# A change to a kernel

A Trainium2 kernel in raw Bass. Each change is traced through the code before it is run; then its result is given, and at the end why.

## The inputs

The reference program's inputs, by name, type and shape:

~~~text
x: float32 [128, 32, 256]
itok_B_1_198: int32 [128]
itok_Bx257_0_4111: int32 [128, 257]
itok_B_37_3939: int32 [128]
L0_cond_weights: float32 [200, 32, 32]
L1_cond_Wq: float32 [256, 256]
L1_cond_Wk: float32 [128, 256]
L1_cond_Wv: float32 [128, 256]
L1_cond_Wo: float32 [256, 256]
L1_cond_q_norm_scale: float32 [32]
L1_cond_k_norm_scale: float32 [32]
L1_cond_k_blocks: float32 [4112, 4, 16, 32]
L1_cond_v_blocks: float32 [4112, 4, 16, 32]
~~~

## The kernel

This version passes the check below. Parts that the changes do not touch are left out, as marked.

~~~python
import numpy as np
import concourse.bass as bass
from concourse import mybir
from contextlib import ExitStack
F32 = mybir.dt.float32
I32 = mybir.dt.int32
ALU = mybir.AluOpType
ACT = mybir.ActivationFunctionType
AX = mybir.AxisListType
P = 128
B, T, D = 128, 32, 256
H, G, HD = 8, 4, 32
H2 = H // G
HALF = HD // 2
BLOCK, WINDOW = 16, 128
NBLK = 257
CACHE = 16 * NBLK
CONDS = 200
EPS = 1e-6
THETA = 10000.0
SCALE = 256.0 ** (-0.5)
BW = G * BLOCK * HD
TOK = G * HD
TPS = P // T
NT = B // TPS
NG = NT // 2
SLOTS = 11
PADDED = 16
BACK = WINDOW // BLOCK
WR = 3
KEYS = SLOTS * BLOCK
CH = KEYS // 2
NW = WR * B
SPREAD = (0, 2, 1)
ORDER = (2, 0, 1)
SKIP = 65536.0
BIG = float(2.0 ** 100)
HUGE = 3.0e38
TWO_PI_A, TWO_PI_B = 6.28125, 0.0019350051879882812
TWO_PI_C = float(2 * np.pi - TWO_PI_A - TWO_PI_B)
ROUND = float(1.5 * 2 ** 23)
PI_IN = 3.1415925
def constants():
# ... lines 44 to 46 left out
    row = lambda a: np.tile(np.asarray(a, np.float64).reshape(1, -1), (P, 1))
    parts = {
        "ident": np.eye(P),
        "ones": np.ones((P, P)),
        "same_quadrant": (p[:, None] // T == p[None, :] // T),
        "token_of_seq": (p[:, None] % TPS == p[None, :] // T),
        "seq_of_slot": (p[:, None] % (2 * TPS) == row(np.arange(8))[:1] % 2 * TPS + row(np.arange(8))[:1] // 2),
        "in_group": (p[:, None] // 8 == np.arange(NG)[None, :]),
        "in_tile": (p[:, None] // TPS == np.arange(NT)[None, :]),
        "eye_t": (p[:, None] % T == np.arange(HD)[None, :]),
        "t": (p % T)[:, None],
# ... lines 58 to 67 left out
    at, n = {}, 0
    for name, a in parts.items():
        at[name] = (n, a.shape[1])
        n += a.shape[1]
    return np.concatenate([a.astype(np.float32) for a in parts.values()], axis=1), at
def build(nc, at, x, cond, table, kv_lens, l0_w, wq, wk, wv, wo, q_scale, k_scale, k_blocks, v_blocks, consts, out):
    with ExitStack() as ctx:
        def sb(name, cols, dt=F32):
            return ctx.enter_context(nc.sbuf_tensor(name, [P, cols], dt))
        def sem(name):
            return ctx.enter_context(nc.semaphore(name))
        l0_rows = nc.dram_tensor("l0_rows", (B, T * HD), F32, kind="Internal").ap()
        new_kv = nc.dram_tensor("new_kv", (B * T, 2 * TOK), F32, kind="Internal").ap()
        upd = [nc.dram_tensor(n, (NW, BW), F32, kind="Internal").ap() for n in ("updated_k", "updated_v")]
        X = sb("x_res", NT * D)
        Q = sb("q_rows", NT * D)
        CST = sb("consts", consts.shape[1])
        WO_T = sb("wo_t", H2 * D)
        WQ_T = sb("wq_t", 2 * D)[:, :]
        RSTD_Q = sb("rstd_q", NT * H)
        ROWS = sb("rows", NW + B)[:, :]
        small = sb("small", 520)
        ints = sb("ints", 120, I32)
        ARENA = sb("arena", 31744)
        def c(name, a=0, b=None):
            s, n = at[name]
            return CST[:, s + a:s + (n if b is None else b)]
# ... lines 95 to 97 left out
        def cut(n):
            s = used[0]
            used[0] += n
            return small[:, s:s + n]
# ... lines 102 to 111 left out
        def icut(n):
            s = n_cols[0]
            n_cols[0] += n
            return ints[:, s:s + n]
# ... lines 116 to 118 left out
        def region(s, n):
            return ARENA[:, s:s + n]
        BASE = [[region(4096 * j + 2048 * kv, BW) for kv in range(2)] for j in range(WR)]
        W_RAW = region(8192, 1536).rearrange("p (o d) -> p o d", d=D)
        TBL_I = ARENA[:, 9728:9728 + NBLK].bitcast(I32)
        TBL = region(9728 + NBLK, NBLK)
        ANG = [region(10242 + 512 * i, NT * HALF) for i in range(3)]
        R0 = 12288
        MERGE = [region(R0 + 4096 * j, BLOCK * 2 * TOK) for j in range(WR)]
        ROW = region(R0, NT * 2 * TOK).rearrange("p (j c) -> p j c", c=2 * TOK)
        A1 = R0 + 8192
        L0_W = region(A1, NT * HD).rearrange("p (j d) -> p j d", d=HD)
        W_DIAG = [region(A1 + 1024 + P * i, P) for i in range(8)]
        W_DIAG4 = [region(A1 + 1024 + 512 * i, 512).rearrange("p (j s d) -> p j s d", j=4, s=TPS) for i in range(2)]
        W_KV = region(A1 + 2048, 2 * D).rearrange("p (c n) -> p c n", c=2)
        X1S = [region(A1 + 2560 + D * i, D) for i in range(2)]
        X1T = [region(A1 + 3072 + D * i, D) for i in range(2)]
        SQ, TA, TB = (region(24576 + 1024 * i, 1024) for i in range(3))
        DIAG = SQ[:, 0:512]
        JUNK = [region(25600 + 2 * B * i, 2 * B) for i in range(8)]
        TABS = [region(27648 + 1024 * i, NT * HD).rearrange("p (j d) -> p j d", d=HD) for i in range(4)]
        COS_Q, SIN_Q, COS_K, SIN_K = TABS
        SS_K, SD_K = RSTD_Q[:, 0:NT * G], RSTD_Q[:, NT * G:2 * NT * G]
        def spare(at_, n):
            return Q[:, T * HD + at_:T * HD + at_ + n]
        MATCHES = spare(0, SLOTS * NW)
        CAND = spare(0, BLOCK * 2 * B).rearrange("p (o j b) -> p o j b", j=2, b=B)
        COVERS = spare(4224, BLOCK * B).rearrange("p (o b) -> p o b", b=B)
        EQ = spare(4224, WR * NW)
        SAME = [region(25600 + NW * i, NW) for i in range(2)]
        SAME_W = [region(25600 + NW * (2 + i), NW) for i in range(2)]
        LHS = [region(29696 + P * i, P) for i in range(2)]
        CODE = spare(4224 + 2048, WR * B)
        XQS = sb("xq_now", D)[:, :]
        XQT = [sb(f"xq_turned{i}", D)[:, :] for i in range(2)]
        KG = [region(8192, BW), region(20480, BW)]
        VG = [region(10240, BW), region(22528, BW)]
        KT = [region(12288, BW), region(4096, BW)]
        VT = [region(14336, BW), region(6144, BW)]
        PR = [region(H * KEYS * i, H * KEYS).rearrange("p (h k) -> p h k", k=KEYS) for i in range(2)]
        PT = [region(16384 + 2048 * i, 2048) for i in range(2)]
        QD = [region(24576 + 1024 * i, 1024).rearrange("p (h n) -> p h n", n=P) for i in range(2)]
        VR = [region(26624 + 1024 * i, 1024) for i in range(2)]
        AT = [region(28672 + D * i, D) for i in range(2)]
        R32 = [region(29184 + D * i, D) for i in range(2)]
        Y = [region(29696 + D * i, D) for i in range(2)]
        QS = [region(30208 + D * i, D) for i in range(2)]
        RB = region(30720, D)
        MASK = [region(30976 + KEYS * i, KEYS) for i in range(2)]
        LOWER = region(31328, KEYS)
        NMAX = [region(31504 + H * i, H) for i in range(2)]
        SUMS = [region(31520 + H * i, H) for i in range(2)]
        PS = [ctx.enter_context(nc.psum_tensor(f"bank{i}", [P, 512], F32)) for i in range(8)]
        S_BANK = ((0, 1, 2, 0), (1, 2, 0, 1))
        S_AGO = ((2, 2, 5, 3), (3, 3, 3, 3))
        O_PS, R_PS, Y_PS = PS[6][:, 0:D], PS[7][:, 0:D], PS[7][:, D:2 * D]
        consts_in, ints_in, w_in, wo_in, gain_in, l0_got, l0_kept, l0_first_in, l0_in = (sem(n) for n in (
            "consts_in", "ints_in", "w_in", "wo_in", "gain_in", "l0_got", "l0_kept", "l0_first_in", "l0_in"))
        x_first_in, x_in, cond_in = sem("x_first_in"), sem("x_in"), sem("cond_in")
        dve_step = sem("dve_step")
        spread_rhs, spread_ps, diag_set, rows_ps, rows_set = (sem(n) for n in (
            "spread_rhs", "spread_ps", "diag_set", "rows_ps", "rows_set"))
        win_set, base_set, lhs_set, idx_ps, idx_set = (sem(n) for n in (
            "win_set", "base_set", "lhs_set", "idx_ps", "idx_set"))
        turned, kept_w, angles, sines, cosines, gains, tables_q, tables_k = (sem(n) for n in (
            "turned", "kept_w", "angles", "sines", "cosines", "gains", "tables_q", "tables_k"))
        l0_w_set, w_diag_set, l0_done, x1s_set, x1_kept, x1_turned, x1t_set, kv_done, kv_kept = (sem(n) for n in (
            "l0_w_set", "w_diag_set", "l0_done", "x1s_set", "x1_kept", "x1_turned", "x1t_set", "kv_done", "kv_kept"))
        k_squared, k_summed, k_root, k_inverted, k_scaled_pool, k_scaled, kv_stored = (sem(n) for n in (
            "k_squared", "k_summed", "k_root", "k_inverted", "k_scaled_pool", "k_scaled", "kv_stored"))
        xq_set, xq_turned, xqt_set, q_done, q_kept = (sem(n) for n in (
            "xq_set", "xq_turned", "xqt_set", "q_done", "q_kept"))
        base_in = [sem(f"base_in{j}") for j in range(WR)]
        won_in = [sem(f"won_in{j}") for j in range(WR)]
        laid_k, laid_v, merged_k, merged_v = (sem(n) for n in (
            "laid_k", "laid_v", "merged_k", "merged_v"))
        laid_first, merged_last = sem("laid_first"), sem("merged_last")
        upd_k_stored, upd_v_stored = ([sem(f"upd_{kv}_stored{j}") for j in range(WR)] for kv in "kv")
        q_squared, q_summed, q_root, q_rstd = (sem(n) for n in ("q_squared", "q_summed", "q_root", "q_rstd"))
        k_in = [sem(f"k_in{i}") for i in range(2)]
        v_in = [sem(f"v_in{i}") for i in range(2)]
        kt_set, vt_set, q_scaled, qd_set, mask_set = (sem(n) for n in (
            "kt_set", "vt_set", "q_scaled", "qd_set", "mask_set"))
        scored, masked, probs, p_turned, p_kept, v_turned, v_kept = (sem(n) for n in (
            "scored", "masked", "probs", "p_turned", "p_kept", "v_turned", "v_kept"))
        inverted, r_set, r_spread, r_kept, summed_o, o_scaled, y_done, y_set = (sem(n) for n in (
            "inverted", "r_set", "r_spread", "r_kept", "summed_o", "o_scaled", "y_done", "y_set"))
        y_sent = [sem(f"y_sent{i}") for i in range(2)]
        KEY_CHUNKS = ((0, 8), (8, 16), (16, 24), (24, 28), (28, NT))
        KC = len(KEY_CHUNKS)
        ROOTS = [slice(G * KEY_CHUNKS[a][0], G * KEY_CHUNKS[b - 1][1]) for a, b in ((0, 2), (2, KC - 1), (KC - 1, KC))]
        QC, QN = 8, NT // 8
        def table_parts(cos_tab, sin_tab, g0):
            sin, cos = (a.rearrange("p (j f) -> p j f", f=HALF) for a in (ANG[1], ANG[2]))
            return [(tab[:, :, HALF * half:HALF * (half + 1)], trig,
                     qk_gain[:, g0 + g:g0 + g + HALF].unsqueeze(1).to_broadcast([P, NT, HALF]))
                    for tab, half, trig, g in ((cos_tab, 0, cos, 0), (cos_tab, 1, cos, HALF),
                                               (sin_tab, 0, sin, HD + HALF), (sin_tab, 1, sin, 0))]
        def lay(copy, merge, base, kv, done, *more):
            copy(merge.rearrange("p (o c) -> p o c", o=BLOCK)[:, :, TOK * kv:TOK * (kv + 1)]
                 .rearrange("p o (g d) -> p g o d", g=G),
                 base[kv].rearrange("p (g o d) -> p g o d", g=G, o=BLOCK), *more).then_inc(done, 1)
        def lay_back(copy, base, merge, kv, done, *more):
            copy(base[kv].rearrange("p (g o d) -> p g o d", g=G, o=BLOCK),
                 merge.rearrange("p (o c) -> p o c", o=BLOCK)[:, :, TOK * kv:TOK * (kv + 1)]
                 .rearrange("p o (g d) -> p g o d", g=G), *more).then_inc(done, 1)
        def keys_of_chunk(n):
            a, b = KEY_CHUNKS[n]
            return ROW[:, a:b, 0:TOK]
        def chunk_flat(buf, n):
            a, b = KEY_CHUNKS[n]
            return buf[:, 0:(b - a) * TOK].rearrange("p (j c) -> p j c", c=TOK)
        def chunk_of(buf, n):
            a, b = KEY_CHUNKS[n]
            return buf[:, 0:(b - a) * TOK].rearrange("p (j g d) -> p j g d", g=G, d=HD)
        def scale_keys(engine, n, done):
            a, b = KEY_CHUNKS[n]
            k4 = keys_of_chunk(n).rearrange("p j (g d) -> p j g d", d=HD)
            engine.tensor_tensor(k4, k4, SD_K[:, G * a:G * b].rearrange("p (j g) -> p j g", g=G)
                                 .unsqueeze(3).to_broadcast([P, b - a, G, HD]), ALU.mult).then_inc(done, 1)
        block = ctx.enter_context(nc.Block())
        @block.sync
        def _(sp):
# ... lines 242 to 249 left out
            sp.dma_start(l0_rows, Q[:, 0:T * HD]).then_inc(l0_kept, 16)
            x_tiles = x.rearrange("(j s) c t -> (s c) j t", s=TPS)
            def load_x(n):
                sp.dma_start(x3[:, 8 * n:8 * n + 8, :], x_tiles[:, 8 * n:8 * n + 8, :]).then_inc(x_in if n else x_first_in, 16)
            load_x(0)
            sp.wait_ge(l0_kept, 16)
            l0_tiles = l0_rows.rearrange("(j s) (c d) -> (s c) j d", s=TPS, d=HD)
            sp.dma_start(L0_W[:, 0:8, :], l0_tiles[:, 0:8, :]).then_inc(l0_first_in, 16)
            sp.dma_start(L0_W[:, 8:NT, :], l0_tiles[:, 8:NT, :]).then_inc(l0_in, 16)
            sp.dma_start(qk_gain[:, 0:HD], q_scale.rearrange("(o d) -> o d", o=1).to_broadcast([P, HD])).then_inc(gain_in, 16)
            sp.dma_start(qk_gain[:, 2 * HD:3 * HD], k_scale.rearrange("(o d) -> o d", o=1).to_broadcast([P, HD])).then_inc(gain_in, 16)
            for o in range(2):
                for e in range(H2):
# ... lines 263 to 267 left out
            def store_new(n, c0, c1):
                a, b = KEY_CHUNKS[n]
                sp.dma_start(new_rows[:, a:b, c0:c1], ROW[:, a:b, c0:c1]).then_inc(kv_stored, 16)
            def store_values(n):
                sp.wait_ge(kv_kept, KEY_CHUNKS[n][1])
                store_new(n, TOK, 2 * TOK)
# ... lines 274 to 282 left out
            for i, j in enumerate(ORDER):
# ... lines 284 to 292 left out
                sp.dma_start(upd[1][P * j:P * (j + 1), :], BASE[j][1]).then_inc(upd_v_stored[j], 16)
            out_tiles = out.rearrange("(j s) c t -> j (s c) t", s=TPS)
            with sp.Fori(0, NG) as g:
                for b2 in range(2):
# ... lines 297 to 302 left out
        def _(pool):
# ... lines 304 to 309 left out
            def add_eye(n):
                if n == 1:
                    pool.wait_ge(l0_in, 16)
                pool.tensor_tensor(L0_W[:, 8 * n:8 * n + 8, :], L0_W[:, 8 * n:8 * n + 8, :],
                                   c("eye_t").unsqueeze(1).to_broadcast([P, 8, HD]), ALU.add).then_inc(l0_w_set, 1)
                pool.wait_ge(l0_w_set, n + 1)
            def w_diag(q):
                if q >= 2:
                    pool.wait_ge(l0_done, 4 * (q - 1))
                wide = [P, 4, TPS, HD]
                pool.tensor_tensor(W_DIAG4[q % 2], L0_W[:, 4 * q:4 * q + 4, :].unsqueeze(2).to_broadcast(wide),
                                   c("same_quadrant").rearrange("p (s d) -> p s d", s=TPS).unsqueeze(1).to_broadcast(wide),
                                   ALU.mult).then_inc(w_diag_set, 1)
            def table_q(n):
                pool.tensor_tensor(*table_parts(COS_Q, SIN_Q, 0)[n], ALU.mult).then_inc(tables_q, 1)
            def key_squares(n):
                k = keys_of_chunk(n)
                pool.wait_ge(kv_kept, KEY_CHUNKS[n][1])
                if n:
                    pool.wait_ge(k_summed, n)
                pool.tensor_tensor(chunk_flat(SQ, n), k, k, ALU.mult).then_inc(k_squared, 1)
            def get_base(j):
                for kv, cache in enumerate((k_blocks, v_blocks)):
                    pool.indirect_dma_start(BASE[j][kv], None, cache.rearrange("n g o d -> n (g o d)"),
                                            bass.IndirectOffsetOnAxis(base_idx[:, j:j + 1], 0),
                                            bounds_check=CACHE - 1, oob_is_err=False).then_inc(base_in[j], 16)
# ... lines 336 to 360 left out
            def gather_cache(g, buf, got, cache):
                pool.indirect_dma_start(buf[g % 2], None, cache.rearrange("n g o d -> n (g o d)"),
                                        bass.IndirectOffsetOnAxis(idx_cache[:, g:g + 1], 0),
                                        bounds_check=CACHE - 1, oob_is_err=False).then_inc(got[g % 2], 16)
            keys, values = (KG, k_in, k_blocks, upd[0]), (VG, v_in, v_blocks, upd[1])
            pool.wait_ge(win_set, 1)
            pool.wait_ge(kv_stored, 16 * 2 * KC)
            for i, j in enumerate(ORDER):
                if i:
                    pool.wait_ge(laid_k, i)
                    pool.wait_ge(laid_v, i)
                else:
                    pool.wait_ge(laid_first, 2)
                for o in range(BLOCK):
                    pool.indirect_dma_start(MERGE[j][:, 2 * TOK * o:2 * TOK * (o + 1)], None, new_kv,
                                            bass.IndirectOffsetOnAxis(win_idx[:, BLOCK * j + o:BLOCK * j + o + 1], 0),
                                            bounds_check=B * T - 1, oob_is_err=False).then_inc(won_in[j], 16)
                if i >= 1:
                    if i == 1:
                        pool.wait_ge(idx_set, 2)
                        pool.wait_ge(upd_k_stored[ORDER[0]], 16)
                        pool.wait_ge(upd_v_stored[ORDER[0]], 16)
                    gather_cache(i - 1, *keys[:3])
                    gather_cache(i - 1, *values[:3])
            def gather_new(g, buf, got, new):
                pool.wait_ge(got[g % 2], 32 * (g // 2) + 16)
                pool.indirect_dma_start(buf[g % 2], None, new,
                                        bass.IndirectOffsetOnAxis(idx_upd[:, g:g + 1], 0),
                                        bounds_check=NW - 1, oob_is_err=False).then_inc(got[g % 2], 16)
            def scale_q(n):
                pool.tensor_tensor(QS[n % 2].rearrange("p (h d) -> p h d", d=HD),
                                   q3[:, n, :].rearrange("p (h d) -> p h d", d=HD),
                                   RSTD_Q[:, H * n:H * (n + 1)].unsqueeze(2).to_broadcast([P, H, HD]),
                                   ALU.mult).then_inc(q_scaled, 1)
            pool.wait_ge(q_rstd, QC)
            scale_q(0)
            scale_q(1)
            for g in range(2):
                for what, stored in ((keys, upd_k_stored), (values, upd_v_stored)):
                    if g == 0:
                        for j in range(WR):
                            pool.wait_ge(stored[j], 16)
                    gather_new(g, what[0], what[1], what[3])
            def asked(n):
                return n // 2 + 2, (keys, values)[n % 2]
            for n in range(NT - 2):
                if n >= 2:
                    g, (buf, got, cache, new) = asked(n - 2)
                    if g < NG:
                        gather_new(g, buf, got, new)
                g, (buf, got, cache, new) = asked(n)
                if g < NG:
                    if n % 2 == 0:
                        pool.wait_ge(kt_set, n + 2)
                    else:
                        pool.wait_ge(vt_set, n + 1)
                    gather_cache(g, buf, got, cache)
                pool.wait_ge(qd_set, n + 1)
                scale_q(n + 2)
        @block.vector
        def _(dve):
            steps = [0]
            def link(ins):
                steps[0] += 1
                ins.then_inc(dve_step, 1)
                dve.wait_ge(dve_step, steps[0])
            dve.wait_ge(ints_in, 32)
            link(dve.tensor_scalar(a_i, kv_i, 4, None, ALU.arith_shift_right))
            dve.tensor_copy(kv_f, kv_i).then_inc(dve_step, 1)
            dve.tensor_copy(TBL, TBL_I).then_inc(dve_step, 1)
            steps[0] += 2
            link(dve.tensor_copy(a_f, a_i))
            dve.wait_ge(consts_in, 16)
            dve.tensor_scalar(by_tile[:, 0:NT], c("in_tile"), kv_f, None, ALU.mult).then_inc(spread_rhs, 1)
            dve.tensor_scalar(by_tile[:, NT:2 * NT], c("in_tile"), a_f, None, ALU.mult).then_inc(spread_rhs, 1)
            link(dve.scalar_tensor_tensor(r_f, a_f, -float(BLOCK), kv_f, ALU.mult, ALU.add))
            link(dve.tensor_scalar(slot_no, c("slot"), a_f, -float(BACK), ALU.add, ALU.add))
            link(dve.tensor_scalar(slot_no, slot_no, 0.0, float(NBLK - 1), ALU.max, ALU.min))
            link(dve.memset(blk, SKIP))
            for s in range(SLOTS):
                dve.scalar_tensor_tensor(MATCHES[:, NBLK * s:NBLK * (s + 1)], c("column"), slot_no[:, s:s + 1], TBL,
                                         ALU.is_equal, ALU.mult, accum_out=blk[:, s:s + 1]).then_inc(dve_step, 1)
            steps[0] += SLOTS
            dve.wait_ge(dve_step, steps[0])
            for j in range(WR):
                dve.tensor_scalar(DIAG[:, B * j:B * (j + 1)], c("ident"), blk[:, BACK + SPREAD[j]:BACK + SPREAD[j] + 1], None,
                                  ALU.mult).then_inc(diag_set, 1)
            dve.tensor_scalar(DIAG[:, NW:NW + B], c("ident"), r_f, None, ALU.mult).then_inc(diag_set, 1)
            dve.tensor_copy(base_idx, blk[:, BACK:BACK + WR]).then_inc(base_set, 1)
            dve.wait_ge(spread_ps, 1)
            link(dve.tensor_scalar(pos, PS[6][:, 0:NT], c("t"), None, ALU.add))
            link(dve.scalar_tensor_tensor(hi, PS[6][:, NT:2 * NT], -float(BLOCK), pos, ALU.mult, ALU.add))
# ... lines 453 to 457 left out
            grid = lambda a: a.rearrange("p (j f) -> p j f", f=HALF)
            link(dve.tensor_tensor(grid(a0), pos.unsqueeze(2).to_broadcast([P, NT, HALF]),
                                   c("inv_freq").unsqueeze(1).to_broadcast([P, NT, HALF]), ALU.mult))
            link(dve.tensor_scalar(a1, a0, float(1 / (2 * np.pi)), ROUND, ALU.mult, ALU.add))
            link(dve.tensor_scalar(a1, a1, ROUND, None, ALU.subtract))
# ... lines 463 to 479 left out
            codes = [CODE[:, B * j:B * (j + 1)] for j in range(WR)]
            dve.tensor_tensor(COVERS, c("off").unsqueeze(2).to_broadcast(per_off),
                              r_row.unsqueeze(1).to_broadcast(per_off), ALU.is_ge).then_inc(dve_step, 1)
            steps[0] += 1
            link(dve.tensor_tensor(codes[0], c("first_code"), r_row, ALU.subtract))
# ... lines 485 to 487 left out
            dve.wait_ge(dve_step, steps[0])
            dve.tensor_tensor(CAND[:, :, 0, :], COVERS, codes[0].unsqueeze(1).to_broadcast(per_off), ALU.mult).then_inc(dve_step, 1)
            steps[0] += 1
            link(dve.scalar_tensor_tensor(CAND[:, :, 1, :], COVERS, 0.0, codes[2].unsqueeze(1).to_broadcast(per_off),
                                          ALU.is_equal, ALU.mult))
            for j in range(WR):
# ... lines 494 to 498 left out
            def last_writer(n, same, codes_, to):
                if n >= len(JUNK):
                    dve.wait_ge(dve_step, first + n - len(JUNK) + 1)
                dve.tensor_tensor_reduce(out=JUNK[n % len(JUNK)][:, 0:codes_.shape[-1]], in0=same, in1=codes_, scale=1.0,
                                         scalar=0.0, op0=ALU.mult, op1=ALU.max, accum_out=to).then_inc(dve_step, 1)
# ... lines 504 to 511 left out
            won3 = won.rearrange("p (j o) -> p j o", o=BLOCK)
            link(dve.tensor_tensor(won3, won3, won_whole.unsqueeze(2).to_broadcast([P, WR, BLOCK]), ALU.max))
            nobody = JUNK[0][:, 0:WR * BLOCK]
            link(dve.tensor_scalar(nobody, won, 0.0, SKIP, ALU.is_equal, ALU.mult))
            link(dve.tensor_tensor(won3, won3, c("off").unsqueeze(1).to_broadcast([P, WR, BLOCK]), ALU.add))
            dve.scalar_tensor_tensor(win_idx, won, -float(BLOCK + 1), nobody, ALU.add, ALU.add).then_inc(win_set, 1)
            dve.wait_ge(win_set, 1)
            def invert_roots(n):
                dve.wait_ge(k_root, n + 1)
                dve.reciprocal(SD_K[:, ROOTS[n]], SD_K[:, ROOTS[n]]).then_inc(k_inverted, 1)
            for n, (a, b) in enumerate(KEY_CHUNKS):
# ... lines 523 to 526 left out
                dve.wait_ge(kv_kept, b)
                dve.tensor_tensor(ta, k4, COS_K[:, a:b, :].unsqueeze(2).to_broadcast([P, b - a, G, HD]),
                                  ALU.mult).then_inc(dve_step, 1)
                for half in range(2):
                    dve.tensor_tensor(tb[:, :, :, HALF * half:HALF * (half + 1)],
                                      k4[:, :, :, HALF * (1 - half):HALF * (2 - half)],
                                      SIN_K[:, a:b, HALF * half:HALF * (half + 1)].unsqueeze(2)
                                      .to_broadcast([P, b - a, G, HALF]), ALU.mult).then_inc(dve_step, 1)
                steps[0] += 3
                dve.wait_ge(k_squared, n + 1)
                dve.tensor_reduce(SS_K[:, G * a:G * b], SQ[:, 0:(b - a) * TOK].rearrange("p (h d) -> p h d", d=HD), AX.X,
                                  ALU.add).then_inc(k_summed, 1)
                dve.wait_ge(dve_step, steps[0])
                link(dve.tensor_tensor(k4, ta, tb, ALU.add))
            invert_roots(1)
            dve.wait_ge(k_inverted, 2)
            for n in range(2, KC - 1):
                scale_keys(dve, n, k_scaled)
            invert_roots(2)
            dve.wait_ge(k_inverted, 3)
            scale_keys(dve, KC - 1, k_scaled)
            for s in range(SLOTS):
                same = SAME[s % 2]
                link(dve.tensor_scalar(same, ROWS[:, 0:NW], blk[:, s:s + 1], None, ALU.is_equal))
                dve.tensor_tensor_reduce(out=SAME_W[s % 2], in0=same, in1=c("writer"), scale=1.0, scalar=0.0,
                                         op0=ALU.mult, op1=ALU.max, accum_out=match[:, s:s + 1]).then_inc(dve_step, 1)
                steps[0] += 1
            dve.wait_ge(dve_step, steps[0])
            link(dve.tensor_scalar(miss, match, 0.0, SKIP, ALU.is_gt, ALU.mult))
            link(dve.tensor_tensor(blk[:, 0:SLOTS], blk[:, 0:SLOTS], miss, ALU.add))
            lhs = [a.rearrange("p (s k) -> p s k", k=PADDED) for a in LHS]
            place = c("seq_of_slot").unsqueeze(2).to_broadcast([P, 8, PADDED])
            link(dve.tensor_tensor(lhs[0], blk.unsqueeze(1).to_broadcast([P, 8, PADDED]), place, ALU.mult))
            link(dve.tensor_scalar(miss, match, 0.0, SKIP, ALU.is_equal, ALU.mult))
            link(dve.scalar_tensor_tensor(blk[:, 0:SLOTS], match, -1.0, miss, ALU.add, ALU.add))
            dve.tensor_tensor(lhs[1], blk.unsqueeze(1).to_broadcast([P, 8, PADDED]), place, ALU.mult).then_inc(lhs_set, 1)
            unit = dve.alloc_register("units_scored")
            dve.reg_mov(unit, 0)
            def spread_q(n, b2):
                dve.wait_ge(q_scaled, n + 1)
                for rg in range(TPS):
                    ins = dve.transpose(QD[b2][T * rg:T * (rg + 1), :, T * rg:T * (rg + 1)],
                                        QS[b2][T * rg:T * (rg + 1), :].rearrange("p (h d) -> p h d", d=HD))
                ins.then_inc(qd_set, 1)
            def mask_lower(n):
                dve.tensor_scalar(LOWER, c("neg_dist"), lo[:, bass.ds(n, 1)], 0.0, ALU.add, ALU.max).then_inc(mask_set, 1)
            def mask(n, b2):
                dve.wait_ge(mask_set, 2 * n + 1)
                dve.scalar_tensor_tensor(MASK[b2], c("dist"), hi[:, bass.ds(n, 1)], LOWER, ALU.subtract, ALU.max).then_inc(mask_set, 1)
            base = steps[0]
            def rotate_q(n):
                tiles = bass.ds(QN * n, QN)
                qt = q3[:, tiles, :].rearrange("p j (h d) -> p j h d", d=HD)
                ta, tb = (a.rearrange("p (j h d) -> p j h d", j=QN, h=H) for a in (TA, TB))
                wide = [P, QN, H, HD]
                dve.wait_ge(q_squared, n + 1)
                dve.tensor_reduce(ss, SQ.rearrange("p (h d) -> p h d", d=HD), AX.X, ALU.add).then_inc(q_summed, 1)
                dve.tensor_tensor(ta, qt, COS_Q[:, tiles, :].unsqueeze(2).to_broadcast(wide), ALU.mult).then_inc(dve_step, 1)
                for half in range(2):
                    dve.tensor_tensor(tb[:, :, :, HALF * half:HALF * (half + 1)],
                                      qt[:, :, :, HALF * (1 - half):HALF * (2 - half)],
                                      SIN_Q[:, tiles, HALF * half:HALF * (half + 1)].unsqueeze(2).to_broadcast([P, QN, H, HALF]),
                                      ALU.mult).then_inc(dve_step, 1)
                dve.wait_ge(dve_step, base + 4 * n + 3)
                dve.tensor_tensor(qt, ta, tb, ALU.add).then_inc(dve_step, 1)
                dve.wait_ge(q_root, n + 1)
                dve.reciprocal(RSTD_Q[:, bass.ds(QN * H * n, QN * H)], sd).then_inc(q_rstd, 1)
                dve.wait_ge(dve_step, base + 4 * n + 4)
            dve.wait_ge(tables_q, 4)
            dve.wait_ge(kv_stored, 16 * 2 * KC)
            for j in ORDER[1:]:
                dve.wait_ge(base_in[j], 32)
                lay(dve.tensor_copy, MERGE[j], BASE[j], 1, laid_v)
            def merge_v(j):
                dve.wait_ge(won_in[j], 16 * BLOCK)
                lay_back(dve.tensor_copy, BASE[j], MERGE[j], 1, merged_v)
            for (a, b), j in zip(((0, 2), (2, 5), (5, QC)), ORDER):
                with dve.Fori(a, b) as n:
                    rotate_q(n)
                if a == 0:
                    dve.wait_ge(idx_ps, 1)
                    dve.tensor_copy(idx_cache, PS[6][:, 0:NG]).then_inc(idx_set, 1)
                    dve.tensor_copy(idx_upd, PS[6][:, NG:2 * NG]).then_inc(idx_set, 1)
                if b < QC:
                    merge_v(j)
                else:
                    steps[0] = base + 4 * QC
                    for b2 in range(2):
                        link(dve.memset(QD[b2], 0.0))
                    mask_lower(0)
                    mask(0, 0)
                    spread_q(0, 0)
            def turn(buf, turned, got, done, g, p, half):
                dve.wait_ge(got[p], 16 * (g - p) + 32)
                cols = slice(BW // 2 * half, BW // 2 * (half + 1))
                dve.transpose(turned[p][:, cols].rearrange("p (g k o) -> p g o k", g=G // 2, o=BLOCK),
                              buf[p][:, cols].rearrange("p (g o d) -> p g o d", g=G // 2, d=HD)).then_inc(done, 1)
            def lower(n, b2, g):
                dve.wait_ge(mask_set, 2 * n + 2)
                dve.reg_add(unit, unit, 1)
                dve.wait_ge(merged_v, WR - 1)
                dve.wait_ge(scored, unit)
                for h2 in range(H2):
                    h = H2 * g + h2
                    dve.tensor_tensor_reduce(out=PR[b2][:, h, :], in0=PS[S_BANK[b2][g]][:, KEYS * h2:KEYS * (h2 + 1)],
                                             in1=MASK[b2], scale=1.0, scalar=HUGE, op0=ALU.add, op1=ALU.min,
                                             accum_out=NMAX[b2][:, h:h + 1]).then_inc(masked, 1)
            def invert(n, b2):
                dve.wait_ge(probs, 8 * n + 8)
                dve.reciprocal(SUMS[b2], SUMS[b2]).then_inc(inverted, 1)
            def repeat_r(n, b2):
                dve.wait_ge(inverted, n + 1)
                dve.tensor_copy(R32[b2].rearrange("p (e g d) -> p e g d", e=H2, g=G),
                                SUMS[b2].rearrange("p (g e) -> p e g", e=H2).unsqueeze(3)
                                .to_broadcast([P, H2, G, HD])).then_inc(r_set, 1)
            def scale_o(n, b2):
                dve.wait_ge(summed_o, n + 1)
                dve.wait_ge(r_kept, n + 1)
                dve.tensor_tensor(AT[b2], O_PS, RB, ALU.mult).then_inc(o_scaled, 1)
            def add_res(n, b2, sent):
                dve.wait_ge(y_done, n + 1)
                if sent is not None:
                    dve.wait_ge(y_sent[b2], sent)
                dve.tensor_tensor(Y[b2], Y_PS, X[:, bass.ds(D * n, D)], ALU.add).then_inc(y_set, 1)
            def stage(n, m, i):
                b2, p, loop = m % 2, m // 2 % 2, not isinstance(n, int)
                new, prev, old = loop or n < NT, loop or 1 <= n <= NT, loop or 2 <= n < NT + 2
                g = 2 * i + p
                more = loop or (new and (b2 == 0 or g + 1 < NG))
                if new:
                    lower(n, b2, 0)
                if loop or n >= 3:
                    sent = 16 * (g - 2 if b2 == 0 else g - 1)
                    add_res(n - 3, 1 - b2, sent if loop or n >= 5 else None)
                if loop or n + 1 < NT:
                    mask_lower(n + 1)
                    spread_q(n + 1, 1 - b2)
                if new:
                    lower(n, b2, 1)
                if prev:
                    invert(n - 1, 1 - b2)
                if loop or n + 1 < NT:
                    mask(n + 1, 1 - b2)
                if prev:
                    repeat_r(n - 1, 1 - b2)
                turn_args = ((VG, VT, v_in, vt_set, g, p), (KG, KT, k_in, kt_set, g + 1, 1 - p))[b2]
                if more:
                    turn(*turn_args, 0)
                if new:
                    lower(n, b2, 2)
                if old:
                    scale_o(n - 2, b2)
                if new:
                    lower(n, b2, 3)
                if more:
                    turn(*turn_args, 1)
            for half in range(2):
                turn(KG, KT, k_in, kt_set, 0, 0, half)
            for n in range(4):
                stage(n, n, 0)
            with dve.Fori(1, NT // 4 - 1) as i:
                for m in range(4):
                    stage(4 * i + m, m, i)
            for n in range(NT - 4, NT + 3):
                stage(n, n % 4, n // 4)
        @block.scalar
        def _(act):
            act.wait_ge(rows_ps, 1)
            act.activation(ROWS, PS[7][:, :], ACT.Copy).then_inc(rows_set, 1)
            for half in range(2):
# ... lines 697 to 702 left out
            def stage_x1(j, slot):
                act.wait_ge(l0_done, j + 1)
                act.activation(X1S[slot], PS[slot][:, 0:D], ACT.Copy).then_inc(x1s_set, 1)
            def keep_x1(j, slot):
                act.activation(X[:, bass.ds(D * j, D)], PS[slot][:, 0:D], ACT.Copy).then_inc(x1_kept, 1)
            def turned_x1(j, slot):
                act.wait_ge(x1_turned, j + 1)
                act.activation(X1T[slot], PS[2 + slot][:, 0:D], ACT.Copy).then_inc(x1t_set, 1)
            def keep_kv(j, slot):
                act.wait_ge(kv_done, j + 1)
                act.activation(ROW[:, bass.ds(j, 1), :].rearrange("p o c -> p (o c)"), PS[4 + slot][:, 0:D],
                               ACT.Copy).then_inc(kv_kept, 1)
            def root_keys(n, summed):
                act.wait_ge(k_summed, summed)
                act.activation(SD_K[:, ROOTS[n]], SS_K[:, ROOTS[n]], ACT.Sqrt, bias=c("eps"), scale=1.0 / HD).then_inc(k_root, 1)
            def tiles8(k):
                for u in range(8):
                    j, slot = 8 * k + u, u % 2
                    static = isinstance(k, int)
                    if static and j == ROOT_AT:
                        root_keys(0, 2)
                    turned_x1(j, slot)
                    if not static or j + 1 < NT:
                        stage_x1(j + 1, 1 - slot)
                        keep_x1(j + 1, 1 - slot)
                    if not static or j:
                        keep_kv(j - 1, 1 - slot)
            ROOT_AT = NT - 3
# ... lines 731 to 748 left out
            def stage_xq(j):
                act.activation(XQS, X[:, bass.ds(D * j, D)], ACT.Copy).then_inc(xq_set, 1)
            def turned_xq(j, slot):
                act.wait_ge(xq_turned, j + 1)
                act.activation(XQT[slot], PS[2 + slot][:, 0:D], ACT.Copy).then_inc(xqt_set, 1)
            def keep_q(j, slot):
                act.wait_ge(q_done, j + 1)
                act.activation(Q[:, bass.ds(D * j, D)], PS[4 + slot][:, 0:D], ACT.Copy).then_inc(q_kept, 1)
            def root_q(n):
                act.wait_ge(q_summed, n + 1)
                act.activation(sd, ss, ACT.Sqrt, bias=c("eps"), scale=1.0 / HD).then_inc(q_root, 1)
            def chunk_q(n):
                static = isinstance(n, int)
                for u in range(QN):
                    j, slot = QN * n + u, u % 2
                    turned_xq(j, slot)
                    if not static or j + 1 < NT:
                        stage_xq(j + 1)
                    if not static or j:
                        keep_q(j - 1, 1 - slot)
                    if u == 0 and (not static or n):
                        square_q(n - 1)
            def square_q(n):
                if not isinstance(n, int) or n:
                    root_q(n - 1)
                act.wait_ge(q_kept, QN * n + QN)
                act.activation(SQ, Q[:, bass.ds(QN * D * n, QN * D)], ACT.Square).then_inc(q_squared, 1)
            def merge_k(j):
                act.wait_ge(won_in[j], 16 * BLOCK)
                lay_back(act.activation, BASE[j], MERGE[j], 0, merged_k, ACT.Copy)
# ... lines 779 to 804 left out
            def exps(n, b2, g):
                for h2 in range(H2):
                    h = H2 * g + h2
                    act.wait_ge(masked, 8 * n + h + 1)
                    act.activation(PR[b2][:, h, :], PR[b2][:, h, :], ACT.Exp, bias=NMAX[b2][:, h:h + 1], scale=-1.0,
                                   accum_out=SUMS[b2][:, h:h + 1]).then_inc(probs, 1)
            def keep_p(n, b2, g):
                act.wait_ge(p_turned, 4 * n + g + 1)
                act.activation(PT[b2][0:CH, 512 * g:512 * (g + 1)], PS[3 + g % 2][0:CH, :], ACT.Copy).then_inc(p_kept, 1)
            def keep_v(n, b2, ch):
                act.wait_ge(v_turned, 2 * n + ch + 1)
                act.activation(VR[b2][0:CH, 512 * ch:512 * (ch + 1)], PS[5][0:CH, :], ACT.Copy).then_inc(v_kept, 1)
            def keep_r(n):
                act.wait_ge(r_spread, n + 1)
                act.activation(RB, R_PS, ACT.Copy).then_inc(r_kept, 1)
            def stage(n, m):
                b2, loop = m % 2, not isinstance(n, int)
                new, prev, old = loop or n < NT, loop or 1 <= n <= NT, loop or 2 <= n < NT + 2
                for g in range(G):
                    if new and g < 3:
# ... lines 825 to 827 left out
                    if prev and g in (1, 3):
                        keep_v(n - 1, 1 - b2, int(g == 3))
                    if prev:
                        keep_p(n - 1, 1 - b2, g)
# ... lines 832 to 841 left out
        def _(pe):
# ... lines 843 to 853 left out
            def layer0(k, u):
                if isinstance(k, int) and 8 * k + u == 8:
                    pe.wait_ge(x_in, 48)
                if u % 4 == 0:
                    pe.wait_ge(w_diag_set, 2 * k + u // 4 + 1)
                pe.matmul(PS[u % 2][:, 0:D], W_DIAG[u % 8], X[:, bass.ds(D * (8 * k + u), D)], start=True, stop=True).then_inc(l0_done, 1)
            def project_kv(slot):
                for half in range(2):
                    ins = pe.matmul(PS[4 + slot][:, 0:D], X1T[slot][:, P * half:P * (half + 1)], W_KV[:, half, :],
                                    start=(half == 0), stop=(half == 1))
                ins.then_inc(kv_done, 1)
            def tiles8(k):
                for u in range(8):
                    j, slot = 8 * k + u, u % 2
                    pe.wait_ge(x1s_set, j + 1)
                    for half in range(2):
                        ins = pe.transpose(PS[2 + slot][:, P * half:P * (half + 1)], X1S[slot][:, P * half:P * (half + 1)], ident)
                    ins.then_inc(x1_turned, 1)
                    if not isinstance(k, int) or j + 1 < NT:
                        layer0(k, u + 1)
                    if not isinstance(k, int) or j:
                        project_kv(1 - slot)
            pe.wait_ge(kept_w, 4)
# ... lines 877 to 891 left out
            def turn_xq(j, slot):
                pe.wait_ge(xq_set, j + 1)
                for half in range(2):
                    ins = pe.transpose(PS[2 + slot][:, P * half:P * (half + 1)], XQS[:, P * half:P * (half + 1)], ident)
                ins.then_inc(xq_turned, 1)
            def project_q(slot):
                for half in range(2):
                    ins = pe.matmul(PS[4 + slot][:, 0:D], XQT[slot][:, P * half:P * (half + 1)],
                                    WQ_T[:, D * half:D * (half + 1)], start=(half == 0), stop=(half == 1))
                ins.then_inc(q_done, 1)
# ... lines 902 to 916 left out
            def keys_of(buf, g, b2):
                return buf[:, 512 * g + 256 * b2:512 * g + 256 * b2 + KEYS]
            def score(n, b2, p, g):
                ago = S_AGO[b2][g]
                if not isinstance(n, int) or 4 * n + g >= ago:
                    pe.wait_ge(masked, 8 * n + 2 * (g - ago + 1))
                for h2 in range(H2):
                    ins = pe.matmul(PS[S_BANK[b2][g]][:, KEYS * h2:KEYS * (h2 + 1)], QD[b2][:, H2 * g + h2, :],
                                    keys_of(KT[p], g, b2), start=True, stop=True)
                ins.then_inc(scored, 1)
            def turn_v(n, b2, p, ch):
                if not isinstance(n, int) or 2 * n + ch >= 1:
                    pe.wait_ge(v_kept, 2 * n + ch)
                for g in range(G):
                    ins = pe.transpose(PS[5][0:CH, P * g:P * (g + 1)],
                                       keys_of(VT[p], g, b2)[:, CH * ch:CH * (ch + 1)], ident)
                ins.then_inc(v_turned, 1)
            def turn_p(n, b2, g):
                if not isinstance(n, int) or 4 * n + g >= 2:
                    pe.wait_ge(p_kept, 4 * n + g - 1)
                pe.wait_ge(probs, 8 * n + 2 * g + 2)
                for ch in range(2):
                    for h2 in range(H2):
                        at_ = P * (H2 * ch + h2)
                        ins = pe.transpose(PS[3 + g % 2][0:CH, at_:at_ + P],
                                           PR[b2][:, H2 * g + h2, CH * ch:CH * (ch + 1)], ident)
                ins.then_inc(p_turned, 1)
            def attend(n, b2):
                if not isinstance(n, int) or n >= 1:
                    pe.wait_ge(o_scaled, n)
                pe.wait_ge(p_kept, 4 * n + 4)
                pe.wait_ge(v_kept, 2 * n + 2)
                o_ps = O_PS.rearrange("p (e t) -> p e t", e=H2)
                for rg in range(TPS):
                    for ch in range(2):
                        for g in range(G):
                            ins = pe.matmul(
                                o_ps[HD * g:HD * (g + 1), :, T * rg:T * (rg + 1)],
                                VR[b2][0:CH, 512 * ch + P * g + HD * rg:512 * ch + P * g + HD * (rg + 1)],
                                PT[b2][0:CH, 512 * g + 256 * ch:512 * g + 256 * (ch + 1)]
                                .rearrange("p (e t) -> p e t", e=H2)[:, :, T * rg:T * (rg + 1)],
                                start=(ch == 0), stop=(ch == 1), tile_position=(0, HD * g), skip_group_check=True)
                ins.then_inc(summed_o, 1)
            def spread_r(n, b2):
                pe.wait_ge(r_set, n + 1)
                if not isinstance(n, int) or n >= 1:
                    pe.wait_ge(y_set, n)
                for e in range(H2):
                    ins = pe.transpose(R_PS[:, P * e:P * (e + 1)], R32[b2][:, P * e:P * (e + 1)], ident)
                ins.then_inc(r_spread, 1)
            def project_o(n, b2):
                pe.wait_ge(o_scaled, n + 1)
                for e in range(H2):
                    ins = pe.matmul(Y_PS, AT[b2][:, P * e:P * (e + 1)], WO_T[:, D * e:D * (e + 1)],
                                    start=(e == 0), stop=(e == H2 - 1))
                ins.then_inc(y_done, 1)
            def stage(n, m):
                b2, p, p_prev = m % 2, m // 2 % 2, (m - 1) // 2 % 2
                loop = not isinstance(n, int)
                new, prev, old = loop or n < NT, loop or 1 <= n <= NT, loop or 2 <= n < NT + 2
                if new:
                    if b2 == 0:
                        pe.wait_ge(kt_set, n + 1)
                    pe.wait_ge(qd_set, n + 1)
                    score(n, b2, p, 0)
                for g in range(G):
# ... lines 983 to 985 left out
                    if prev and g in (1, 3):
                        if b2 == 1 and g == 1:
                            pe.wait_ge(vt_set, n + 1)
                        turn_v(n - 1, 1 - b2, p_prev, int(g == 3))
                    if prev:
                        turn_p(n - 1, 1 - b2, g)
# ... lines 992 to 1004 left out
def kernel(x, itok_B_1_198, itok_Bx257_0_4111, itok_B_37_3939, L0_cond_weights, L1_cond_Wq, L1_cond_Wk, L1_cond_Wv,
# ... lines 1006 to 1009 left out
    table, at = constants()
    ins = {
        "x": x, "cond": itok_B_1_198, "table": itok_Bx257_0_4111, "kv_lens": itok_B_37_3939, "l0_w": L0_cond_weights,
        "wq": L1_cond_Wq, "wk": L1_cond_Wk, "wv": L1_cond_Wv, "wo": L1_cond_Wo,
        "q_scale": L1_cond_q_norm_scale, "k_scale": L1_cond_k_norm_scale,
        "k_blocks": L1_cond_k_blocks, "v_blocks": L1_cond_v_blocks, "consts": table,
    }
    arrays = {f"in_{n}": np.ascontiguousarray(a) for n, a in ins.items()}
    aps = {n: nc.dram_tensor(f"in_{n}", a.shape, mybir.dt.from_np(a.dtype), kind="ExternalInput").ap()
           for n, a in ((k[3:], v) for k, v in arrays.items())}
    out = nc.dram_tensor("out", (B, T, D), F32, kind="ExternalOutput").ap()
    build(nc, at, out=out, **aps)
    return run_bass_kernel_spmd(nc, [arrays], core_ids=[0]).results[0]["out"]
~~~

## The check

Each version is built for the chip and then run in the instruction-level simulator with its race detector on. The run must end, and the outputs must be finite and agree with the reference within bounds. A version can fail by a data race, a semaphore race, a deadlock, NaN or inf, wrong values, a read of memory that it has not written, or a refusal by the build. The simulator fills memory that was never written with NaN and refuses most reads of bytes that still belong to an earlier tile.

## Change 1, to the kernel above

~~~diff
--- before.py
+++ after.py
@@ -164,6 +164,7 @@
         Y = [region(29696 + D * i, D) for i in range(2)]
         QS = [region(30208 + D * i, D) for i in range(2)]
         RB = region(30720, D)
+        QT = XQT
         MASK = [region(30976 + KEYS * i, KEYS) for i in range(2)]
         LOWER = region(31328, KEYS)
         NMAX = [region(31504 + H * i, H) for i in range(2)]
@@ -199,6 +200,7 @@
         v_in = [sem(f"v_in{i}") for i in range(2)]
         kt_set, vt_set, q_scaled, qd_set, mask_set = (sem(n) for n in (
             "kt_set", "vt_set", "q_scaled", "qd_set", "mask_set"))
+        qt_set = sem("qt_set")
         scored, masked, probs, p_turned, p_kept, v_turned, v_kept = (sem(n) for n in (
             "scored", "masked", "probs", "p_turned", "p_kept", "v_turned", "v_kept"))
         inverted, r_set, r_spread, r_kept, summed_o, o_scaled, y_done, y_set = (sem(n) for n in (
@@ -392,9 +394,19 @@
                                    q3[:, n, :].rearrange("p (h d) -> p h d", d=HD),
                                    RSTD_Q[:, H * n:H * (n + 1)].unsqueeze(2).to_broadcast([P, H, HD]),
                                    ALU.mult).then_inc(q_scaled, 1)
+            def spread_q(n):
+                pool.wait_ge(qt_set, n + 1)
+                if n >= 2:
+                    pool.wait_ge(scored, 4 * (n - 1))
+                wide = [P, H, TPS, T]
+                pool.tensor_tensor(QD[n % 2].rearrange("p h (s t) -> p h s t", s=TPS),
+                                   QT[n % 2].rearrange("p (h t) -> p h t", t=T).unsqueeze(2).to_broadcast(wide),
+                                   c("same_quadrant").rearrange("p (s t) -> p s t", s=TPS).unsqueeze(1).to_broadcast(wide),
+                                   ALU.mult).then_inc(qd_set, 1)
             pool.wait_ge(q_rstd, QC)
             scale_q(0)
             scale_q(1)
+            spread_q(0)
             for g in range(2):
                 for what, stored in ((keys, upd_k_stored), (values, upd_v_stored)):
                     if g == 0:
@@ -403,7 +415,11 @@
                     gather_new(g, what[0], what[1], what[3])
             def asked(n):
                 return n // 2 + 2, (keys, values)[n % 2]
-            for n in range(NT - 2):
+            for n in range(NT - 1):
+                spread_q(n + 1)
+                if n >= NT - 2:
+                    continue
+                scale_q(n + 2)
                 if n >= 2:
                     g, (buf, got, cache, new) = asked(n - 2)
                     if g < NG:
@@ -415,8 +431,6 @@
                     else:
                         pool.wait_ge(vt_set, n + 1)
                     gather_cache(g, buf, got, cache)
-                pool.wait_ge(qd_set, n + 1)
-                scale_q(n + 2)
         @block.vector
         def _(dve):
             steps = [0]
@@ -562,12 +576,11 @@
             dve.tensor_tensor(lhs[1], blk.unsqueeze(1).to_broadcast([P, 8, PADDED]), place, ALU.mult).then_inc(lhs_set, 1)
             unit = dve.alloc_register("units_scored")
             dve.reg_mov(unit, 0)
-            def spread_q(n, b2):
+            def turn_q(n, b2):
                 dve.wait_ge(q_scaled, n + 1)
-                for rg in range(TPS):
-                    ins = dve.transpose(QD[b2][T * rg:T * (rg + 1), :, T * rg:T * (rg + 1)],
-                                        QS[b2][T * rg:T * (rg + 1), :].rearrange("p (h d) -> p h d", d=HD))
-                ins.then_inc(qd_set, 1)
+                if not isinstance(n, int) or n >= 2:
+                    dve.wait_ge(qd_set, n - 1)
+                dve.transpose(QT[b2], QS[b2]).then_inc(qt_set, 1)
             def mask_lower(n):
                 dve.tensor_scalar(LOWER, c("neg_dist"), lo[:, bass.ds(n, 1)], 0.0, ALU.add, ALU.max).then_inc(mask_set, 1)
             def mask(n, b2):
@@ -611,11 +624,9 @@
                     merge_v(j)
                 else:
                     steps[0] = base + 4 * QC
-                    for b2 in range(2):
-                        link(dve.memset(QD[b2], 0.0))
                     mask_lower(0)
                     mask(0, 0)
-                    spread_q(0, 0)
+                    turn_q(0, 0)
             def turn(buf, turned, got, done, g, p, half):
                 dve.wait_ge(got[p], 16 * (g - p) + 32)
                 cols = slice(BW // 2 * half, BW // 2 * (half + 1))
@@ -660,7 +671,7 @@
                     add_res(n - 3, 1 - b2, sent if loop or n >= 5 else None)
                 if loop or n + 1 < NT:
                     mask_lower(n + 1)
-                    spread_q(n + 1, 1 - b2)
+                    turn_q(n + 1, 1 - b2)
                 if new:
                     lower(n, b2, 1)
                 if prev:
~~~

### Trace

1. Hunks in order.
 - `QT = XQT` gives the two `xq_turned` buffers ([128,256] each) a second name.
 - A semaphore `qt_set` is added.
 - Pool gains `spread_q(n)`, which reads QT and `same_quadrant`, writes all of `QD[n % 2]` and increments `qd_set`.
 - Pool calls `spread_q(0)` before the first `gather_new`.
 - Its main loop becomes `range(NT - 1)`, opening with `spread_q(n + 1)`, then `scale_q(n + 2)`, then the gathers. The old tail `wait_ge(qd_set, n + 1)` goes.
 - DVE `spread_q` becomes `turn_q`: one transpose QS to QT.
 - The two `memset(QD[b2])` go.
 - The stage call is renamed.

2. Constants: T=32, TPS=4, NT=32, NG=16, QC=8, QN=4, H=8, D=256.

3. Values. Old code put q of sequence s, head h at `QD[32s+d, h, 32s+t]`, with zero elsewhere from the memset. The Trainium skill on VectorE says its transpose gives independently transposed 32×32 blocks, not one full transpose. Thus `dve.transpose(QT[b2], QS[b2])` on [128,256] gives `QT[32s+d, 32h+t]`. Pool then computes `QD[32s+d, h, 32s'+t] = QT[32s+d, 32h+t] * same_quadrant[32s+d, 32s'+t]`. `same_quadrant` is `p // T == p // T`, so only s'=s survives. Same layout, and every one of 1024 columns is written, so the removed memset leaves no unwritten byte. Finite q times 0 is 0.

4. Operand legality. QD as `p h (s t)` is [128,8,4,32], in0 has strides 32,0,1 and in1 strides 0,32,1: partition plus three dims, the form `w_diag` issues on the same engine. All are SBUF fp32, so no GpSimd PSUM access. The transpose operands have equal shapes, 128 partitions and 256 columns, all multiples of 32. `turn` already transposes 128 partitions with many blocks of 32. The flat 2-D form carries the same element stream as `p (h d)`.

5. Is XQT free at `turn_q(0)`? Its last users are ACT `turned_xq` (write) and PE `project_q` (read). DVE `rotate_q(7)` waits `q_squared` 8. ACT's `square_q(7)` waits `q_kept` 4·7+4=32, and each `keep_q(j)` waits `q_done` j+1. So all 32 projections are complete before `q_squared` reaches 8. The chain covers both buffers.

6. Is the QD storage free? QD[0] is 24576..25600, which is SQ; QD[1] is 25600..26624, which is TA. The last SQ write is ACT `square_q(7)`, ordered by `q_squared`. The last SQ read is the DVE reduce: it increments `q_summed`, ACT's root waits for that, and DVE waits `q_root` 8 before the reciprocal. The last TA read is the add, covered by `dve.wait_ge(dve_step, base + 4 * n + 4)` at the end of rotate. `turn_q(0)` follows those waits and Pool waits `qt_set` 1. JUNK and SAME tenants are earlier DVE work whose `dve_step` counts lie below that wait. No overlap stays open.

7. The removed `link` memsets also advanced `dve_step`. No later printed DVE line waits on `dve_step` after that point, and `mask_lower(0)` uses `mask_set`. Nothing is short by two.

8. QT reuse. `turn_q(n)` overwrites QT[n%2], last read by Pool `spread_q(n-2)`, whose `qd_set` increment makes n-1. The wait is `qd_set >= n - 1`: for n=2, value 1; n=16, 15; n=31, 30. Exact. The static guard skips only 0 and 1.

9. QS reuse. `scale_q(n+2)` writes the buffer `turn_q(n)` reads. With the old wait gone, the preceding `spread_q(n+1)` has waited `qt_set` n+2, above the n+1 needed. The skill warns that consecutive Pool instructions are no barrier between cores, but here each Pool instruction works within its own partitions. scale and spread share no written buffer, and the cross-partition step is done on DVE after the full `q_scaled` increment.

10. QD reuse. `spread_q(n)` waits `scored >= 4 * (n - 1)`. PE adds four per tile, so 4 covers tile 0 for n=2, 60 covers tiles 0..14 for n=16, and 120 covers 0..29 for n=31. The skill states MATMULs complete in program order, so the increment on the second of each pair covers both. PE reads new QD after `qd_set` n+1, once per spread.

11. Can the new waits close a cycle? Start: Pool `spread_q(0)` waits for `turn_q(0)`, which needs `q_scaled` 1 (given) and rotation that Pool already awaited through `q_rstd` 8. It needs no `gather_new`. Pool then issues groups 0 and 1, DVE turns K of group 0 (`kt_set` 2), and stage 0's `lower` needs only `qd_set` 1.
 Pool n=0: `spread_q(1)` waits for `qt_set` 2, set in stage 0 after `lower(0,0,0)`, with `q_scaled` already 2. Then `scale_q(2)` makes 3, and `kt_set` 2 is met.
 Pool n=1: `turn_q(2)` in stage 1 needs `q_scaled` 3 and `qd_set` 1, both met. Scored 4 is met from stage 0. PE stage 1 needs `qd_set` 2, met at n=0.

12. Do the later gathers arrive too late? At trip n, Pool needs DVE through stage n-1 plus the early part of stage n. Keys of group g are turned in stage 2g-1, and their `gather_new` is in trip 2g-2, which needs only stage 2g-2's `turn_q`. Values of g are turned in stage 2g with their request in trip 2g-1. For g=8: trips 14 and 15 against stages 15 and 16. Each comes one stage ahead. `gather_cache` at even n waits `kt_set` n+2, reached in stage n-1; at odd n it waits `vt_set` n+1, also stage n-1.

13. End. Trip 29 does spread 30, scale 31 and `asked(27)`: values of group 15. Trip 30 does spread 31 on `qt_set` 32 from stage 30, then `continue`. Totals: 32 scales, 32 turns, 32 spreads. PE's last wait is `qd_set` 32. The PE and ACT stages are partly left out; their unseen lines are unchanged and not judged.

14. Semaphore races: `qt_set` is incremented only by DVE, `qd_set` now only by Pool, and `scored` only by PE. One more semaphore is added, and no SBUF is.

15. Weighing: no fault is found. The riskiest access is Pool's overwrite of QD while PE may still score from it, closed by `pool.wait_ge(scored, 4 * (n - 1))`. Next is the reuse of XQT, closed by `q_kept` 32 behind `q_squared` 8. The residual risk is the builder's view of the flat transpose. The forecast is a pass.

Verdict before the run: it passes the check (chance of passing: 88 in 100).

### Result

The version passed the check. It also gave the right result on a Trainium2 chip.

## Why change 1 passed

A near version failed with a data race:

~~~text
RaceCondition: Serialization hazard (Pool instruction with Q7 core 2 reading SBUF partitions 32-47 then Pool instruction with Q7 core 0 reading SBUF partitions 32-47): the earlier instruction completes at semaphore $175 >= 16 and engine Pool has only waited for $175 >= 0 when the current instruction issues; two Q7 cores both reading, or both writing, the same 16 SBUF partitions at the same time can corrupt data and hang the Pool engine (seen on trn2 hardware). Make the Pool engine wait for the earlier instruction's completion before it issues the current one.
Earlier instruction:
[cut]
~~~

From that version to this one:

~~~diff
--- before.py
+++ after.py
@@ -201,5 +201,5 @@
         kt_set, vt_set, q_scaled, qd_set, mask_set = (sem(n) for n in (
             "kt_set", "vt_set", "q_scaled", "qd_set", "mask_set"))
-        qt_set, qd_zero = sem("qt_set"), sem("qd_zero")
+        qt_set = sem("qt_set")
         scored, masked, probs, p_turned, p_kept, v_turned, v_kept = (sem(n) for n in (
             "scored", "masked", "probs", "p_turned", "p_kept", "v_turned", "v_kept"))
@@ -399,12 +399,12 @@
                 if n >= 2:
                     pool.wait_ge(scored, 4 * (n - 1))
-                for rg in range(TPS):
-                    ins = pool.tensor_copy(QD[n % 2][T * rg:T * (rg + 1), :, T * rg:T * (rg + 1)],
-                                           QT[n % 2][T * rg:T * (rg + 1), :].rearrange("p (h t) -> p h t", t=T))
-                ins.then_inc(qd_set, 1)
+                wide = [P, H, TPS, T]
+                pool.tensor_tensor(QD[n % 2].rearrange("p h (s t) -> p h s t", s=TPS),
+                                   QT[n % 2].rearrange("p (h t) -> p h t", t=T).unsqueeze(2).to_broadcast(wide),
+                                   c("same_quadrant").rearrange("p (s t) -> p s t", s=TPS).unsqueeze(1).to_broadcast(wide),
+                                   ALU.mult).then_inc(qd_set, 1)
             pool.wait_ge(q_rstd, QC)
             scale_q(0)
             scale_q(1)
-            pool.wait_ge(qd_zero, 2)
             spread_q(0)
             for g in range(2):
@@ -625,6 +625,4 @@
                 else:
                     steps[0] = base + 4 * QC
-                    for b2 in range(2):
-                        dve.memset(QD[b2], 0.0).then_inc(qd_zero, 1)
                     mask_lower(0)
                     mask(0, 0)
~~~

The easiest place to break was how the Pool engine fills the diagonal blocks of QD. The near version used four `pool.tensor_copy` calls on `QD[n % 2][T * rg:T * (rg + 1), ...]`, starting at partitions 0, 32, 64 and 96. Q7 cores are counted from the operand's start partition, so the copy with `rg` = 1 gives partitions 32-47 to core 0. An instruction that starts at 0 and spans the tile gives them to core 2.

The message reports that pair: core 2 reading, then core 0 reading, with no wait by Pool for the earlier completion. The later one is likely the `rg` = 1 copy. The earlier cannot be the `rg` = 0 copy, which spans 32 partitions. It is a wider Pool instruction from start 0, which the cut text does not name.

The passing line is one `pool.tensor_tensor(QD[n % 2].rearrange("p h (s t) -> p h s t", s=TPS), ...)` over all 128 partitions. Core k then serves the same 16 partitions in `spread_q` and `scale_q`. `c("same_quadrant")` writes the zeros that the memsets used to supply. The rule comes from the message and the settled core map. Reuse of QD is held by `pool.wait_ge(scored, 4 * (n - 1))`.

The trace in hindsight. The forecast was right. Step 9 decided it, with "each Pool instruction works within its own partitions", but it never tied this to start partition 0, the property the near version lost. Step 3 correctly showed that the mask leaves no unwritten byte.

Step 11 is false in "stage 0's `lower` needs only `qd_set` 1": `lower` waits `mask_set` 2, `merged_v` 2 and `scored` 1, and PE also waits `kt_set` 1. Step 12 is false in "needs only stage 2g-2's `turn_q`": `spread_q(2g-1)` also waits `scored` 4(2g-2), and `gather_new` waits `got`. Neither changes the result.

Steps 5 and 6 rest partly on left-out calls of `square_q(7)` and `root_q(7)`. The pass settles the doubt over the flat transpose.

To carry over. When work moves to the Pool engine, compare its start partitions with those of the earlier Pool instructions that Pool does not yet know complete: slices starting at 32, 64 or 96 beside full-width ones put two Q7 cores on the same 16 partitions, a hazard where both read or both write them, unless Pool waits for the earlier completion or an explicit drain stands between.
